# A change to a kernel

A Trainium2 kernel in raw Bass. Each change is traced through the code before it is run; then its result is given, and at the end why.

## The inputs

The reference program's inputs, by name, type and shape:

~~~text
x: float32 [8, 100, 512]
ctx_1024: float32 [8, 722, 512]
mask_BxS2_bk0: bool [8, 722]
L0_ffn_gate: float32 [512, 16]
L0_ffn_W1: float32 [16, 512, 1024]
L0_ffn_b1: float32 [16, 1024]
L0_ffn_W2: float32 [16, 1024, 512]
L0_ffn_b2: float32 [16, 512]
L1_xattn_ln_x_g: float32 [512]
L1_xattn_ln_x_b: float32 [512]
L1_xattn_ln_l_g: float32 [512]
L1_xattn_ln_l_b: float32 [512]
L1_xattn_q_gamma: float32 [64]
L1_xattn_k_gamma: float32 [64]
L1_xattn_W_q: float32 [512, 512]
L1_xattn_W_kv: float32 [512, 1024]
L1_xattn_W_out: float32 [512, 512]
L1_xattn_b_out: float32 [512]
L1_ffn_Wg: float32 [4, 512]
L1_ffn_bg: float32 [4]
L1_ffn_Wi: float32 [2048, 512]
L1_ffn_Wo: float32 [512, 2048]
L1_ffn_A: float32 [4, 4, 512]
L1_ffn_B: float32 [4, 2048, 4]
~~~

## The kernel

This version passes the check below. Parts that the changes do not touch are left out, as marked.

~~~python
import numpy as np
import concourse.bass as bass
from concourse import mybir
from contextlib import ExitStack
FP32 = mybir.dt.float32
BF16 = mybir.dt.bfloat16
I32 = mybir.dt.int32
U32 = mybir.dt.uint32
ALU = mybir.AluOpType
ACT = mybir.ActivationFunctionType
AX = mybir.AxisListType.X
B, S, D = 8, 100, 512
C = 722
P = 128
KD = D // P
CT = -(-C // P)
# ... lines 17 to 23 stand in the diff
E_N, H = 16, 1024
HJ = H // P
TOPK = 3
SLOT_TILES = B * S * TOPK // P + E_N
XT = B * S
KC = P
NK = KC + S
NG = 3
NTB = SLOT_TILES + NG
BIG = 1e30
EPS = 1e-5
def allocator(nc, ctx):
# ... lines 36 to 40 left out
    def sb(name, shape, dt=FP32):
        return ctx.enter_context(nc.sbuf_tensor(name, shape, dt))
    def pb(name, shape):
        n = 1
        for m in shape[1:]:
            n *= m
        bank = ctx.enter_context(nc.psum_tensor(name, [P, 512], FP32))[0:shape[0], 0:n]
        return bank if len(shape) == 2 else bank.rearrange("p (a b) -> p a b", b=shape[2])
    def sem(name):
        used.append(nc.alloc_semaphore(name))
        return used[-1]
    return sb, pb, sem
def make_linker(eng, sem):
    def link(ins):
        sem[1] += 1
        ins.then_inc(sem[0], 1)
        eng.wait_ge(sem[0], sem[1])
    return link
def distances(nc, io, res):
    ctx = ExitStack()
    with ctx:
        sb, pb, sem = allocator(nc, ctx)
# ... lines 63 to 66 left out
        mv = sb("mv_a", [S, B, 2])
# ... lines 68 to 77 left out
        ds = sb("ds", [P, 2, CT, ST])
        tp = [pb(f"tpa{i}", [P, KD, P]) for i in range(2)]
        pbb = [pb(f"pbb{i}", [P, 512]) for i in range(2)]
        pd = [[pb(f"pd{i}", [P, 512]) for i in range(2)], [t[:, :, :].rearrange("p k s -> p (k s)") for t in tp]]
        pa = [pb(f"pa{i}", [P, CT]) for i in range(2)]
# ... lines 83 to 85 left out
        st_ok, var_ok, rs_ok, xl_ok = sem("st_ok"), sem("var_ok"), sem("rs_ok"), sem("xl_ok")
        tp_ok, xt_ok, xq_ok, bb_mm, bb_ok = sem("tp_ok"), sem("xt_ok"), sem("xq_ok"), sem("bb_mm"), sem("bb_ok")
        aa_ok, pd_ok, d2_ok, ds_ok = sem("aa_ok"), sem("pd_ok"), sem("d2_ok"), sem("ds_ok")
# ... lines 89 to 94 stand in the diff
        flag, one8, runs, pos = sb("flag", [P, B]), sb("one8", [P, B]), sb("runs", [P, B]), res["pos"]
        prk, ptk = pbb[1][:, 400:400 + CT * B], pbb[1][:, 400 + CT * B:400 + 2 * CT * B]
        m0, m_in, lower0, tri_ok, kept_ok, rk_ok = (sem(n) for n in ("m0", "m_in", "lower0", "tri_ok", "kept_ok", "rk_ok"))
        block = ctx.enter_context(nc.Block())
        def keep_ranks(dve, link):
# ... lines 100 to 107 left out
            link(dve.scalar_tensor_tensor(pos[:, :, :], pos[:, :, :], 1.0, kept[:, :, :], ALU.add, ALU.mult))
            link(dve.tensor_scalar(pos[:, :, :], pos[:, :, :], -1.0, None, ALU.add))
            link(dve.tensor_scalar(flag[:, :], off[:, CT, :], float(KC), None, ALU.is_gt))
            link(dve.tensor_tensor_scan(runs[:, :], one8[:, :], flag[:, :], 0.0, ALU.mult, ALU.add))
            dve.tensor_copy(res["flag"][:, 0:B], flag[:, :])
            dve.tensor_scalar(res["flag"][:, B:B + 1], runs[:, B - 1:B], 1.0, None, ALU.is_ge)
            link(dve.tensor_copy(res["runs"][:, 1:B + 1], runs[:, :]))
        def store(act, b):
# ... lines 116 to 130 stand in the diff
            for b in range(B):
                if b >= NCT:
# ... lines 133 to 137 left out
            for b in range(B - NCT - 1, B):
                load_cost(sp, b)
# ... lines 140 to 145 stand in the diff
            pool.affine_select(out=ident[:, :], in_=ident[:, :], compare_op=ALU.not_equal, fill=1.0, base=0,
                               pattern=[[-1, P]], channel_multiplier=1).then_inc(id1, 1)
            pool.memset(lower[:, :], 1.0).then_inc(lower0, 1)
            pool.memset(onesb[:, :], 1.0).then_inc(tri_ok, 1)
            pool.wait_ge(lower0, 1)
            pool.affine_select(out=lower[:, :], in_=lower[:, :], compare_op=ALU.is_gt, fill=0.0, base=0,
                               pattern=[[1, P]], channel_multiplier=-1).then_inc(tri_ok, 1)
            pool.wait_ge(m_in, 16 * CT)
            pool.tensor_copy(kept[:, :, :], mask8[:, :, :]).then_inc(kept_ok, 1)
            pool.memset(ds[:, :, :, 0:PAD], BIG).then_inc(pads_set, 1)
        @block.vector
        def _(dve):
            link = make_linker(dve, res["dve_chain"])
            dve.memset(d2[:, :, :, :], 0.0).then_inc(zf, 1)
            for g in range(B // 2):
# ... lines 161 to 163 left out
                dve.tensor_scalar(rstd[:, bs], mv[:, bs, 1], EPS, None, ALU.add).then_inc(var_ok, 1)
                dve.wait_ge(st_ok, g + 1)
                link(dve.reciprocal(rstd[:, bs], rstd[:, bs]))
                for b in (2 * g, 2 * g + 1):
                    dve.tensor_scalar(xl[:, b, :], x_sb[:, b, :], mv[:, b, 0:1], rstd[:, b:b + 1],
                                      ALU.subtract, ALU.mult).then_inc(xl_ok, 1)
# ... lines 170 to 177 left out
            def squares(b):
                dve.wait_ge(aa_mm, b + 1)
                dve.tensor_copy(aa[:, b * CT:b * CT + CT - 1], pa[b % 2][:, 0:CT - 1])
                dve.tensor_copy(aa[0:CR[-1], b * CT + CT - 1:b * CT + CT], pa[b % 2][0:CR[-1], CT - 1:CT]).then_inc(aa_ok, 1)
# ... lines 182 to 205 left out
        def roots(act, b):
            act.wait_ge(rs_ok, b + 1)
            if b >= 2:
                act.wait_ge(ds_out[b % 2], 32 * (b // 2))
            if b == 0:
                act.wait_ge(pads_set, 1)
            act.activation(ds[:, b % 2, :, PAD:ST], d2[:, b % 2, :, :], ACT.Sqrt).then_inc(ds_ok, 1)
            store(act, b)
        @block.scalar
        def _(act):
            def keep_T(b):
                act.wait_ge(tp_ok, b + 1)
                act.activation(xlT[:, :, b * S:(b + 1) * S], tp[b % 2][:, :, 0:S], ACT.Copy, scale=-2.0).then_inc(xt_ok, 1)
# ... lines 219 to 226 left out
            for n in range(B + 3):
                if n < B:
# ... lines 229 to 231 left out
                    act.activation(cq[n % 2][:, :, :], cT[n % NCT][:, :, :], ACT.Square).then_inc(cq_ok, 1)
                if n == 0:
                    for g in range(2):
                        act.wait_ge(xt_ok, 4 * g + 4)
                        act.activation(xlq[:, :, g * 400:(g + 1) * 400], xlT[:, :, g * 400:(g + 1) * 400], ACT.Square,
                                       scale=0.5).then_inc(xq_ok, 1)
# ... lines 238 to 240 left out
        def _(pe):
# ... lines 242 to 274 left out
            pe.matmul(prk[:, :], lower[:, :], kept[:, :, :].rearrange("p t b -> p (t b)"), start=True, stop=True).then_inc(rk_ok, 1)
# ... lines 276 to 283 left out
                products(n)
def warp(nc, io, res):
# ... lines 286 to 327 stand in the diff
            pool.iota(where[:, :, 0], pattern=[[0, CT]], base=0, channel_multiplier=1,
                      allow_small_or_imprecise_dtypes=True).then_inc(cs, 1)
            pool.iota(where[:, :, 1], pattern=[[1, CT]], base=0, channel_multiplier=0,
                      allow_small_or_imprecise_dtypes=True).then_inc(cs, 1)
            pool.memset(onesw[:, :], 1.0).then_inc(cs, 1)
            pool.iota(base[:, :], pattern=[[C, B]], base=0, channel_multiplier=0,
                      allow_small_or_imprecise_dtypes=True).then_inc(cs, 1)
            pool.wait_ge(cs, 5)
        def select(pool, b):
            if b >= 2:
                pool.wait_ge(idx_mm, b - 1)
            for t in range(CT):
                ins = pool.tensor_scalar(sel[b % 2][:, t, :], slots_row[:, :], pos[:, t, b:b + 1], None, ALU.is_equal)
            ins.then_inc(sel_ok, 1)
# ... lines 342 to 350 left out
        def read_index(act, b):
            act.wait_ge(idx_mm, b + 1)
            act.copy(idxf[:, b:b + 1], pidx[b % 2][:, 0:1])
            act.copy(t128[:, b:b + 1], pidx[b % 2][:, 1:2])
            act.copy(fill[:, b, :], pfil[b % 2][0:S, :]).then_inc(idx_rd, 1)
        def finish_index(pool):
            pool.wait_ge(idx_rd, B)
            pool.tensor_scalar(t128[:, :], t128[:, :], float(P), None, ALU.mult).then_inc(idx_step, 1)
            pool.wait_ge(idx_step, 1)
            pool.tensor_tensor(idxf[:, :], idxf[:, :], t128[:, :], ALU.add).then_inc(idx_step, 1)
            pool.wait_ge(idx_step, 2)
# ... lines 362 to 501 stand in the diff
    link(ins)
    for i in range(n):
        ins = dve.bn_aggr(mv[:, i, :], stats[:, i, :])
    link(ins)
def route(nc, io, res):
    ctx = ExitStack()
    with ctx:
# ... lines 509 to 518 stand in the diff
        prob = sb("prob", [S, B, E_N])
        lmax, lsum = sb("lmax", [S, B]), sb("lsum", [S, B])
# ... lines 521 to 527 left out
        before = sb("before", [S, S])
        tot = sb("tot", [S, B, E_N])
        off = sb("off", [S, B + 1, E_N])
        ntile, tiles_to, one_e = sb("ntile", [S, E_N]), sb("tiles_to", [S, E_N]), sb("one_e", [S, E_N])
        slot = sb("slot", [S, B, E_N])
# ... lines 533 to 539 stand in the diff
        tile0, slot0, token = sb("tile0", [S, NT + 1]), sb("slot0", [S, P]), sb("token", [S, TOPK, B])
        tnum, within, dump = sb("tnum", [S, KB]), sb("within", [S, KB]), sb("dump", [P, 2])
        where_to = sb("where_to", [P, NT])
        ptab = pb("ptab", [P, 3 * NT])
        over_ok, tile_ok, of_ok, in_ok, tab_mm, idx_ok, kept_rows = (sem(n) for n in (
            "over_ok", "tile_ok", "of_ok", "in_ok", "tab_mm", "idx_ok", "kept_rows"))
        px = [pb(f"px{i}", [S, D]) for i in range(2)]
        pt = [pb(f"pt{i}", [P, KD, P]) for i in range(2)]
# ... lines 548 to 554 stand in the diff
        block = ctx.enter_context(nc.Block())
# ... lines 556 to 565 stand in the diff
                sp.wait_ge(xn_ok, b + 1)
                sp.dma_start(res["sum_d"][b * S:(b + 1) * S, :], x_sb[:, b, :]).then_inc(kept_rows, 16)
                sp.dma_start(res["xn_d"][b * S:(b + 1) * S, :], xn[:, b, :]).then_inc(kept_rows, 16)
            sp.wait_ge(kept_rows, 32 * B)
        @block.gpsimd
        def _(pool):
            pool.iota(iota_e[:, :], pattern=[[1, E_N]], base=0, channel_multiplier=0,
# ... lines 573 to 575 left out
            pool.affine_select(out=before[:, :], in_=before[:, :], compare_op=ALU.is_gt, fill=0.0, base=0,
                               pattern=[[1, S]], channel_multiplier=-1).then_inc(cs_ok, 1)
# ... lines 578 to 590 left out
            pool.tensor_tensor(of_tile[:, :, 0, :], over[:, :, 0:NT], over[:, :, 1:NT + 1], ALU.subtract).then_inc(tile_ok, 1)
            pool.wait_ge(tile_ok, 1)
            pool.tensor_tensor(of_tile[:, :, 1, :], of_tile[:, :, 0, :],
                               token[:, :, :].rearrange("p k b -> p (k b)").unsqueeze(2).broadcast_to([S, KB, NT]), ALU.mult).then_inc(of_ok, 1)
            pool.tensor_tensor(of_tile[:, :, 2, :], of_tile[:, :, 0, :],
                               res["gates"][:, :, :].rearrange("p k b -> p (k b)").unsqueeze(2).broadcast_to([S, KB, NT]), ALU.mult).then_inc(of_ok, 1)
            pool.wait_ge(idx_ok, 1)
            pool.wait_ge(kept_rows, 32 * B)
            for i in range(NG):
                pool.indirect_dma_start(out=res["xg_sb"][:, i, :], out_offset=None, in_=res["xn_d"],
                                        in_offset=bass.IndirectOffsetOnAxis(ap=res["gidx"][:, i:i + 1], axis=0)).then_inc(res["xg_in"][i], 16)
        @block.tensor
        def _(pe):
# ... lines 604 to 618 left out
            def logits(b):
                if b == 0:
                    pe.wait_ge(gate_in, 16)
# ... lines 622 to 650 left out
        def _(dve):
            link = make_linker(dve, res["dve_chain"])
            dve.memset(one_e[:, :], 1.0)
            def widen(b):
                n, m = b * CT, b % NPF * CT
                dve.wait_ge(path_in[b], 32)
                if b >= NPF:
                    dve.wait_ge(px_ok, b - NPF + 1)
                dve.tensor_copy(pathf[:, m:m + CT - 1, :], pathb[:, n:n + CT - 1, :])
                dve.tensor_copy(pathf[0:CR[-1], m + CT - 1, :], pathb[0:CR[-1], n + CT - 1, :]).then_inc(pathf_ok, 1)
# ... lines 661 to 667 left out
            for b in range(B):
# ... lines 669 to 675 left out
                dve.tensor_scalar(rstd[:, b:b + 1], mv[:, b, 1:2], EPS, None, ALU.add).then_inc(var_ok, 1)
                dve.wait_ge(st_ok, b + 1)
                link(dve.reciprocal(rstd[:, b:b + 1], rstd[:, b:b + 1]))
                dve.tensor_scalar(xn[:, b, :], x_sb[:, b, :], mv[:, b, 0:1], rstd[:, b:b + 1], ALU.subtract, ALU.mult).then_inc(xn_ok, 1)
# ... lines 680 to 741 left out
INNER, HEADS, DH = 512, 8, 64
NKD = C + S
def experts(nc, io, res):
    ctx = ExitStack()
    with ctx:
        sb, pb, sem = allocator(nc, ctx)
# ... lines 748 to 754 left out
        stats, mv = sb("stats_e", [S, 2, B, 6]), sb("mv_e", [S, 2, B, 2])
# ... lines 756 to 762 left out
        ph = [bank[:, 0:P] for bank in banks]
        py = pb("py", [P, D])
# ... lines 765 to 781 left out
        def _(sp):
            def bias(e, u):
# ... lines 784 to 844 left out
        def _(act):
# ... lines 846 to 850 left out
            with act.Fori(0, E_N - 1, 2) as e:
                for u in range(2):
                    t0, t1 = tiles_of(act, e + u)
                    with act.Fori(t0, t1) as w:
                        for j in range(HJ):
                            act.wait_ge(h_mm, 8 * w + j + 1)
                            act.activation(hT[:, j, :], ph[j % NH][:, :], ACT.Relu,
                                           bias=b1[:, bass.ds((e + u) * HJ + j, 1)]).then_inc(relu_ok, 1)
# ... lines 859 to 878 left out
            dve.tensor_scalar(kb[:, :, 0:KC], res["fill"][:, :, :], -BIG, BIG, ALU.mult, ALU.add)
# ... lines 880 to 951 left out
def attend(nc, io, res):
    ctx = ExitStack()
    with ctx:
        sb, pb, sem = allocator(nc, ctx)
        ident, rows, lat = res["ident"], res["rows_k"], res["lat"]
# ... lines 957 to 974 left out
        least = [sb(f"least{u}", [S, HEADS]) for u in range(2)]
# ... lines 976 to 995 left out
        LAT = KC
# ... lines 997 to 1004 left out
        def product(pe, n, idx):
            c0, c1 = (LAT, NK) if idx in (0, 1, 3) else (0, KC)
# ... lines 1007 to 1020 left out
        def scores(pe, b, u, h):
            pe.wait_ge(least_ok, 8 * b + h + 1)
            lo = DH * (h % 2)
# ... lines 1024 to 1124 left out
        def _(act):
# ... lines 1126 to 1135 left out
            def prepare(n, u, i):
                first = isinstance(n, int) and n == 0
                if i == 1:
                    act.wait_ge(t_mm, 6 * n + 2)
                    for k in range(KD):
                        ins = act.activation(lnT[:, k, LAT:NK], bt[:, k * P:k * P + S], ACT.Identity,
                                             scale=vec[:, 2, k:k + 1], bias=vec[:, 3, k:k + 1])
# ... lines 1143 to 1280 left out
def attend_full(nc, io, res):
# ... lines 1282 to 1287 left out
    with ctx:
        sb, pb, sem = allocator(nc, ctx)
# ... lines 1290 to 1292 left out
        stats, mv, rstd = sb("stats_d", [P, CT, 6]), sb("mv_d", [P, CT, 2]), sb("rstd_d", [P, CT])
        spare = [res["tiles"][:, B + i * NT:B + (i + 1) * NT, :] for i in range(3)]
        rows = spare[0]
# ... lines 1296 to 1300 left out
        bias = sb("bias_d", [S, NKD])
# ... lines 1302 to 1304 left out
        low, least, total, rtot = sb("low_d", [S, 2]), sb("least_d", [S, 1]), sb("total_d", [S, HEADS]), sb("rtot_d", [S, HEADS])
# ... lines 1306 to 1329 left out
        def _(pe):
            def body(b, r):
# ... lines 1332 to 1336 left out
                def turned(dst, src, rr):
# ... lines 1338 to 1357 left out
                for h in range(HEADS):
                    lo, c, hd = DH * (h % 2), h // 2, slice(h * DH, (h + 1) * DH)
# ... lines 1360 to 1398 left out
        def _(dve):
# ... lines 1400 to 1403 left out
            def body(b, r):
# ... lines 1405 to 1474 left out
                for h in range(HEADS):
                    take()
                    for i, bank in enumerate((b0, b1)):
                        dve.tensor_tensor_reduce(out=sc[:, i * HALF:(i + 1) * HALF], in0=bank[0:S, 0:HALF], in1=bias[:, i * HALF:(i + 1) * HALF],
                                                 scale=1.0, scalar=3e38, op0=ALU.add, op1=ALU.min, accum_out=low[:, i:i + 1])
# ... lines 1480 to 1507 left out
def feed_forward(nc, io, res):
    ctx = ExitStack()
    with ctx:
        sb, pb, sem = allocator(nc, ctx)
        x_sb, ident, ones = res["x"], res["ident"], res["ones"]
        Wi, WoT = res["Wmem"][:, :].rearrange("p (k f) -> p k f", f=F), sb("WoT", [P, FJ, D])
# ... lines 1514 to 1516 left out
        stats, mv, rstd = sb("stats_f", [S, B, 6]), sb("mv_f", [S, B, 2]), sb("rstd_f", [S, B])
        xn = sb("xn_f", [S, B, D])
# ... lines 1519 to 1538 left out
        turned = [bx] * 4 + bank + [bx]
# ... lines 1540 to 1592 left out
        def _(pe):
# ... lines 1594 to 1633 left out
            def base(i):
# ... lines 1635 to 1644 left out
            def down(i):
# ... lines 1646 to 1679 left out
        def _(dve):
            link = make_linker(dve, res["dve_chain"])
            for g in range(0, B, 2):
# ... lines 1683 to 1687 left out
                dve.tensor_scalar(rstd[:, g:g + 2], mv[:, g:g + 2, 1], EPS, None, ALU.add).then_inc(var_ok, 1)
                dve.wait_ge(root_ok, g // 2 + 1)
                link(dve.reciprocal(rstd[:, g:g + 2], rstd[:, g:g + 2]))
                for b in two:
                    dve.tensor_scalar(xn[:, b, :], x_sb[:, b, :], mv[:, b, 0:1], rstd[:, b:b + 1], ALU.subtract, ALU.mult).then_inc(xn_ok, 1)
# ... lines 1693 to 1699 left out
            dve.tensor_tensor(sc4, sc4, lmax[:, :].unsqueeze(2).broadcast_to([S, B, E_L]), ALU.subtract).then_inc(sub_ok, 1)
# ... lines 1701 to 1728 left out
            for i in range(4):
# ... lines 1730 to 1732 left out
                dve.tensor_tensor(wdiag[i % 2][:, :, :], ident[0:S, 0:S].unsqueeze(1).broadcast_to([S, B // 2, S]),
                                  top[:, g * B // 2:(g + 1) * B // 2, k:k + 1].broadcast_to([S, B // 2, S]), ALU.mult).then_inc(rep_ok, 1)
# ... lines 1735 to 1738 left out
            def weigh(i, k):
# ... lines 1740 to 1743 left out
                dve.scalar_tensor_tensor((h1, h2)[k][i % 2][:, :], bank[i % NBK][:, 0:NT4], 0.0, wb[k][:, g * NT4:(g + 1) * NT4],
                                         ALU.max, ALU.mult).then_inc((read1, read2)[k], 1)
# ... lines 1746 to 1749 left out
            def finish(b):
                dve.wait_ge(back_mm, b + 1)
                dve.tensor_tensor(x_sb[:, b, :], x_sb[:, b, :], turned[b][0:S, :], ALU.add).then_inc(acc_rd, 1)
# ... lines 1753 to 1765 left out
def build(nc, io, scratch):
    ctx = ExitStack()
    with ctx:
        sb, pb, sem = allocator(nc, ctx)
        res = dict(scratch)
# ... lines 1771 to 1776 left out
        res["fill"] = sb("fill", [S, B, KC], BF16)
        res["xg_sb"] = sb("xg_sb", [P, NG, D])
        res["Wmem"] = sb("Wmem", [P, 2 * KD * H])
        res["W_first"] = res["Wmem"][:, 0:KD * H].rearrange("p (k h) -> p k h", h=H)
        res["W_second"] = res["Wmem"][:, KD * H:2 * KD * H].rearrange("p (j d) -> p j d", d=D)
        res["w1_in"], res["w2_in"] = [sem(f"w1_in{u}") for u in range(2)], [sem(f"w2_in{u}") for u in range(2)]
        res["xg_in"] = [sem(f"xg_in{i}") for i in range(NG)]
        res["table"] = sb("table", [S, E_N + 2], I32)
# ... lines 1785 to 1795 stand in the diff
        res["rows_k"] = sb("rows_k", [P, B, D])
        res["kbias"] = sb("kbias", [S, B, NK])
        res["att"] = sb("att", [P, B, D])
        with ExitStack() as attn:
            def at(name, shape):
                return attn.enter_context(nc.sbuf_tensor(name, shape, FP32))
# ... lines 1802 to 1811 left out
def kernel(**inputs):
# ... lines 1813 to 1817 left out
    ctx_rows = _np.ascontiguousarray(inputs["ctx_1024"])
    arrays = {"x": _np.ascontiguousarray(inputs["x"]), "ctx": ctx_rows,
# ... lines 1820 to 1834 left out
              "ctxT": _np.ascontiguousarray(ctx_rows.transpose(0, 2, 1))}
    io = {n: nc.dram_tensor("in_" + n, a.shape, _mybir.dt.from_np(a.dtype), kind="ExternalInput").ap() for n, a in arrays.items()}
    io["out"] = nc.dram_tensor("out", (8, 100, 512), FP32, kind="ExternalOutput").ap()
# ... lines 1838 to 1844 stand in the diff
~~~

## The check

Each version is built for the chip and then run in the instruction-level simulator with its race detector on. The run must end, and the outputs must be finite and agree with the reference within bounds. A version can fail by a data race, a semaphore race, a deadlock, NaN or inf, wrong values, a read of memory that it has not written, or a refusal by the build. The simulator fills memory that was never written with NaN and refuses most reads of bytes that still belong to an earlier tile.

## Change 1, to the kernel above

~~~diff
--- before.py
+++ after.py
@@ -17,7 +17,7 @@
 CR = [min(P, C - P * t) for t in range(CT)]
 NB = P // B
 BL = -(-C // NB)
-SK = 2
+SK = 1
 ST = S + SK * (NB - 1)
 PAD = ST - S
 CP = NB * BL
@@ -89,6 +89,8 @@
         ds_out = [sem(f"ds_out{i}") for i in range(2)]
         zf, pads_set = sem("zf"), sem("pads_set")
         TPT = 3
+        below = sb("below", [CP - C, B, ST])
+        below_set, below_out = sem("below_set"), sem("below_out")
         mask8, kept = sb("mask8", [P, CT, B], mybir.dt.uint8), sb("kept", [P, CT, B], BF16)
         lower, onesb = sb("lower", [P, P], BF16), sb("onesb", [P, P], BF16)
         tot, off = sb("tot_k", [P, CT, B]), sb("off_k", [P, CT + 1, B])
@@ -116,15 +118,19 @@
             act.wait_ge(ds_ok, b + 1)
             act.dma_start(res["dist"][b, 0:P * (CT - 1), :].rearrange("(t p) j -> p t j", p=P),
                          ds[:, b % 2, 0:CT - 1, :]).then_inc(ds_out[b % 2], 16)
-            act.dma_start(res["dist"][b, P * (CT - 1):CP, :], ds[0:CP - P * (CT - 1), b % 2, CT - 1, :]).then_inc(ds_out[b % 2], 16)
+            act.dma_start(res["dist"][b, P * (CT - 1):C, :], ds[0:CR[-1], b % 2, CT - 1, :]).then_inc(ds_out[b % 2], 16)
         def load_cost(sp, b):
             sp.wait_ge(ds_out[b % 2], 32 * (b // 2 + 1))
             blocks = bass.AP(tensor=res["dist"].tensor, offset=b * CP * ST + PAD, ap=[[BL * ST - SK, NB], [1, BL * ST]])
-            sp.dma_start(res["cost_mem"][b:P:B, 0:BL * ST], blocks).then_inc(res["c_in"], 16)
+            if b == 0:
+                sp.wait_ge(below_out, 16)
+            sp.dma_start(res["cost_mem"][b * NB:(b + 1) * NB, 0:BL * ST], blocks).then_inc(res["c_in"], 16)
         @block.sync
         def _(sp):
             for g in range(B // 2):
                 sp.dma_start(x_sb[:, 2 * g:2 * g + 2, :], io["x"][2 * g:2 * g + 2].rearrange("b s d -> s b d")).then_inc(x_in[g], 16)
+            sp.wait_ge(below_set, 1)
+            sp.dma_start(res["dist"][:, C:CP, :].rearrange("b r s -> r b s"), below[:, :, :]).then_inc(below_out, 16)
             sp.wait_ge(m0, 1)
             for t in range(CT):
                 sp.dma_start(mask8[0:CR[t], t, :], io["maskT"][t * P:t * P + CR[t], :]).then_inc(m_in, 16)
@@ -140,6 +146,7 @@
         @block.gpsimd
         def _(pool):
             pool.memset(mask8[:, :, :], 0).then_inc(m0, 1)
+            pool.memset(below[:, :, :], BIG).then_inc(below_set, 1)
             pool.memset(ident[:, :], 0.0).then_inc(id0, 1)
             pool.memset(ones[:, :], 1.0).then_inc(on, 1)
             pool.wait_ge(id0, 1)
@@ -286,42 +293,80 @@
     ctx = ExitStack()
     with ctx:
         sb, pb, sem = allocator(nc, ctx)
-        cost_mem, cost = res["cost_mem"], res["cost"]
-        path = cost_mem[:, 0:(BL + 2) * ST // 2].bitcast(BF16).rearrange("p (a s) -> p a s", s=ST)
-        rise = cost_mem[:, (BL + 2) * ST // 2:(BL + 2) * ST].bitcast(BF16).rearrange("p (a s) -> p a s", s=ST)
-        reach_mem = sb("reach_mem", [P, (BL + 2) * ST])
-        reach = reach_mem[:, 0:(BL + 1) * (ST + 1)].rearrange("p (a s) -> p a s", s=ST + 1)
-        UP = (BL + 1) * (ST + 1)
-        reach_up = res["Wmem"][:, 0:UP].rearrange("p (a s) -> p a s", s=ST + 1)
-        path_down = reach_up[:, :, :].rearrange("p a s -> p (a s)")[:, 0:BL * ST // 2 + 1].bitcast(BF16)[:, 0:BL * ST].rearrange("p (a s) -> p a s", s=ST)
-        step_min = sb("step_min", [P, BL])
-        lastrow = sb("lastrow", [P, 1])
-        down = sb("down", [P, P])
-        up = sb("up", [P, P], BF16)
-        move = reach_mem[:, 0:(BL + 2) * ST // 2].bitcast(BF16).rearrange("p (a s) -> p a s", s=ST)
-        CH = ST // 2
-        late = res["ctx_rows"][:, (B - 1) * CT:B * CT, :].rearrange("p t d -> p (t d)")
-        best = late[:, 0:BL * CH].rearrange("p (a s) -> p a s", s=CH)
-        moved = sem("moved")
-        diag = res["Wmem"][:, UP:UP + BL * CH // 2].bitcast(BF16).rearrange("p (a s) -> p a s", s=CH)
-        flow = sb("flow", [P, BL + 2], BF16)
-        into = sb("into", [P, BL + 1], BF16)
-        ph = [pb(f"ph{i}", [P, 512]) for i in range(4)]
-        c_in, k_set, k2_set = res["c_in"], sem("k_set"), sem("k2_set")
-        scanned, handed, scanned_r, handed_r = sem("scanned"), sem("handed"), sem("scanned_r"), sem("handed_r")
-        least, flowed, summed = sem("least"), sem("flowed"), sem("summed")
-        p_out = sem("p_out")
-        ctx_rows, rows_in = res["ctx_rows"], sem("rows_in")
-        turned, row_out = sem("turned"), sem("row_out")
-        last_rows = C - (NB - 1) * BL
-        U = len(ph)
-        pos, fill = res["pos"], res["fill"]
+        ctx_rows, pos, fill = res["ctx_rows"], res["pos"], res["fill"]
+        rowwise = res["cost_mem"][:, 0:BL * ST].rearrange("p (a s) -> p s a", s=ST)
+        cost = res["Wmem"][:, 0:ST * BL].rearrange("p (s a) -> p s a", a=BL)
+        reach = res["reach_mem"][:, 0:(ST + 1) * (BL + 1)].rearrange("p (s a) -> p s a", a=BL + 1)
+        NC, NO = 2 * BL + 1, 2 * BL + 2
+        late = ctx_rows[:, (B - 2) * CT:B * CT, :].rearrange("p t d -> p (t d)")
+        code = late[:, 0:ST * NC // 2 + 1].bitcast(BF16)[:, 0:ST * NC].rearrange("p (s c) -> p s c", c=NC)
+        walk = res["cost_mem"][:, 0:ST * NO // 2].bitcast(BF16).rearrange("p (s c) -> p s c", c=NO)
+        enter = sb("enter", [P, NC], BF16)
+        path = res["path_sb"]
+        CW, W0, WN = 15, ST * BL, 15 * BL
+        diag_left, up_lower = [[res["Wmem"][:, W0 + (2 * i + j) * WN:W0 + (2 * i + j + 1) * WN].rearrange("p (s a) -> p s a", a=BL)
+                                for i in range(2)] for j in range(2)]
+        lower = ctx_rows[:, (B - 4) * CT:(B - 2) * CT, :].rearrange("p t d -> p (t d)")[:, 0:ST * BL].rearrange("p (s a) -> p s a", a=BL)
+        LEFT_CODE, FLOOR = -7.0, -9.0
+        OWN = 6
+        own_low, own_left, own_off = (sb("own_low", [P, OWN, BL]), sb("own_left", [P, OWN, BL], BF16), sb("own_off", [P, OWN, BL], BF16))
+        seed = sb("seed", [P, 1])
+        one, minus2, minus3, tiny, lastrow = (sb(n, [P, w]) for n, w in (("one", 1), ("minus2", 1), ("minus3", 1), ("tiny", 1), ("lastrow", B)))
         sel = [res["xg_sb"][:, i, 0:CT * KC // 2].bitcast(BF16).rearrange("p (t c) -> p t c", c=KC) for i in range(2)]
         slots_row, where, onesw = sb("slots_row", [P, KC]), sb("where", [P, CT, 2], BF16), sb("onesw", [P, P], BF16)
         idxf, t128, base = sb("idxf", [P, B]), sb("t128", [P, B]), sb("base_k", [P, B])
         pidx, pfil = [pb(f"pidx{i}", [P, 2]) for i in range(2)], [pb(f"pfil{i}", [P, KC]) for i in range(2)]
+        c_in, rows_in = res["c_in"], sem("rows_in")
+        edge0, edge_ok, const_ok = sem("edge0"), sem("edge_ok"), sem("const_ok")
+        cost_ok, least, handed, scanned = sem("cost_ok"), sem("least"), sem("handed"), sem("scanned")
+        differ, signs, mixed, kind, kind_rd, code_ok = (sem(n) for n in ("differ", "signs", "mixed", "kind", "kind_rd", "code_ok"))
+        act_step = [sem("act_step"), 0]
+        entered, handed_r, scanned_r, walked, path_ok = (sem(n) for n in ("entered", "handed_r", "scanned_r", "walked", "path_ok"))
         cs, sel_ok, idx_mm, idx_rd, idx_step = sem("cs_k"), sem("sel_ok"), sem("idx_mm"), sem("idx_rd"), sem("idx_step")
+        p_out = [sem(f"p_out{b}") for b in range(B)]
+        last_rows = C - (NB - 1) * BL
+        assert last_rows < BL
         block = ctx.enter_context(nc.Block())
+        turns = [(0, 4), (4, 16)] + [(q, min(q + 16, ST)) for q in range(16, ST, 16)]
+        chunks = [(q, q + CW) for q in range(0, 6 * CW, CW)] + [(6 * CW, 102), (102, ST - OWN)]
+        own = (ST - OWN, ST)
+        copies = [(99, ST), (83, 99), (67, 83), (51, 67), (35, 51), (19, 35), (7, 19), (2, 7), (0, 2)]
+        from_above = [(i - 1) % NB + NB * (i // NB) for i in range(32)]
+        from_below = [(i + 1) % NB + NB * (i // NB) for i in range(32)]
+        def subtract(pool, i):
+            q0, q1 = chunks[i]
+            w, u = q1 - q0, i % 2
+            pool.wait_ge(scanned, q1)
+            if i >= 2:
+                pool.wait_ge(code_ok, i - 1)
+                pool.wait_ge(kind_rd, i - 1)
+            pool.tensor_tensor(diag_left[u][:, 0:w, :], reach[:, q0:q1, 0:BL], reach[:, q0:q1, 1:BL + 1], ALU.subtract).then_inc(differ, 1)
+            pool.tensor_tensor(up_lower[u][:, 0:w, :], reach[:, q0 + 1:q1 + 1, 0:BL], lower[:, q0:q1, :], ALU.subtract).then_inc(differ, 1)
+        def mix(pool, i):
+            w, u = chunks[i][1] - chunks[i][0], i % 2
+            pool.wait_ge(signs, i + 1)
+            pool.tensor_tensor(up_lower[u][:, 0:w, :], up_lower[u][:, 0:w, :], diag_left[u][:, 0:w, :], ALU.subtract).then_inc(mixed, 1)
+        def last_code(pool, i):
+            (q0, q1), u = chunks[i], i % 2
+            pool.wait_ge(kind, i + 1)
+            pool.tensor_scalar(code[:, q0:q1, NC - 1], up_lower[u][:, 0:q1 - q0, 0], 2.0, None, ALU.is_lt).then_inc(kind_rd, 1)
+        def take_signs(act, link, i):
+            w, u = chunks[i][1] - chunks[i][0], i % 2
+            x, y = diag_left[u][:, 0:w, :], up_lower[u][:, 0:w, :]
+            act.wait_ge(differ, 2 * i + 2)
+            link(act.activation(y, y, ACT.Sign))
+            act.activation(x, x, ACT.Sign, bias=tiny[:, 0:1])
+            act.activation(y, y, ACT.Copy, scale=4.0).then_inc(signs, 1)
+        def take_kind(act, link, i):
+            (q0, q1), u = chunks[i], i % 2
+            y = up_lower[u][:, 0:q1 - q0, :]
+            act.wait_ge(mixed, i + 1)
+            link(act.activation(y, y, ACT.Relu))
+            link(act.activation(y, y, ACT.Abs, bias=minus3[:, 0:1]))
+            act.activation(y, y, ACT.Square, bias=minus2[:, 0:1]).then_inc(kind, 1)
+            act.wait_ge(kind, i + 1)
+            act.activation(code[:, q0:q1, NC - 2:0:-2], y, ACT.Identity, scale=-2.0, bias=one[:, 0:1])
+            act.activation(code[:, q0:q1, NC - 3:1:-2], y[:, :, 1:BL], ACT.Identity, scale=1.0, bias=minus2[:, 0:1]).then_inc(code_ok, 1)
         def keep_constants(pool):
             pool.iota(slots_row[:, :], pattern=[[1, KC]], base=0, channel_multiplier=0,
                       allow_small_or_imprecise_dtypes=True).then_inc(cs, 1)
@@ -362,140 +407,130 @@
             pool.tensor_tensor(idxf[:, :], idxf[:, :], base[:, :], ALU.add).then_inc(idx_step, 1)
             pool.wait_ge(idx_step, 3)
             pool.tensor_copy(res["idx_k"][:, :], idxf[:, :])
-        def turn_rows(eng, copy, rows):
-            eng.wait_ge(scanned, SK + 2 * (ST - SK))
-            for a in rows:
-                copy(reach_up[:, BL - a, :], reach[:, a, :]).then_inc(turned, 1)
-        def moves(dve, c, link):
-            cd, cu, cl = reach_up[:, 1:BL + 1, c:c + CH], reach_up[:, 1:BL + 1, c + 1:c + CH + 1], reach_up[:, 0:BL, c:c + CH]
-            mv, rs = move[:, 1:BL + 1, c:c + CH], rise[:, 1:BL + 1, c:c + CH]
-            dve.tensor_tensor(mv, cl, cu, ALU.is_lt)
-            link(dve.tensor_tensor(best[:, :, :], cu, cl, ALU.min))
-            link(dve.tensor_tensor(diag[:, :, :], cd, best[:, :, :], ALU.is_le))
-            link(dve.tensor_tensor(mv, mv, diag[:, :, :], ALU.is_gt))
-            link(dve.tensor_tensor(mv, mv, diag[:, :, :], ALU.subtract))
-            link(dve.tensor_scalar(rs, mv, 0.0, None, ALU.is_equal))
-        def rows_out(eng, copy, rows):
-            eng.wait_ge(scanned_r, ST)
-            for a in rows:
-                copy(path_down[:, a, :], path[:, BL - a, :]).then_inc(row_out, 1)
         @block.sync
         def _(sp):
             for b in range(B):
-                if b == B - 1:
-                    sp.wait_ge(moved, 1)
+                if b == B - 4:
+                    sp.wait_ge(scanned, ST)
+                    sp.wait_ge(code_ok, len(chunks))
+                if b == B - 2:
+                    sp.wait_ge(scanned_r, ST)
                 sp.dma_start(ctx_rows[:, b * CT:b * CT + CT - 1, :],
                              io["ctx"][b, 0:P * (CT - 1), :].rearrange("(t p) d -> p t d", p=P)).then_inc(rows_in, 16)
                 sp.dma_start(ctx_rows[0:CR[-1], b * CT + CT - 1, :], io["ctx"][b, P * (CT - 1):C, :]).then_inc(rows_in, 16)
-            sp.wait_ge(row_out, BL)
-            for k in range(NB):
-                r = BL if k < NB - 1 else last_rows
-                sp.dma_start(res["path"][:, k * BL:k * BL + r, :],
-                             path_down[k * B:(k + 1) * B, 0:r, SK * k:SK * k + S]).then_inc(p_out, 16)
-            sp.wait_ge(p_out, 16 * NB)
+            for b in range(B):
+                sp.wait_ge(p_out[b], 16)
+                sp.dma_start(res["pathb"][:, b * CT:b * CT + CT - 1, :],
+                             res["path"][b, 0:P * (CT - 1), PAD:ST].rearrange("(t p) j -> p t j", p=P)).then_inc(res["path_in"][b], 16)
+                sp.dma_start(res["pathb"][0:CR[-1], b * CT + CT - 1, :], res["path"][b, P * (CT - 1):C, PAD:ST]).then_inc(res["path_in"][b], 16)
             sp.wait_ge(rows_in, 32 * B)
         @block.gpsimd
         def _(pool):
-            pool.memset(reach[:, 0, 0:SK + 1], BIG).then_inc(k_set, 1)
-            pool.memset(reach[:, 1:BL + 1, 0], BIG).then_inc(k_set, 1)
-            pool.memset(down[:, :], 0.0).then_inc(k_set, 1)
-            pool.memset(up[:, :], 0.0).then_inc(k_set, 1)
-            pool.memset(lastrow[:, :], 0.0).then_inc(k_set, 1)
-            pool.wait_ge(k_set, 5)
-            pool.affine_select(out=lastrow[:, :], in_=lastrow[:, :], compare_op=ALU.is_gt, fill=1.0, base=P - B,
-                               pattern=[[0, 1]], channel_multiplier=-1).then_inc(k2_set, 1)
-            pool.memset(reach[0:B, 0, 0:1], 0.0).then_inc(k2_set, 1)
-            pool.affine_select(out=down[:, :], in_=down[:, :], compare_op=ALU.not_equal, fill=1.0, base=B,
-                               pattern=[[-1, P]], channel_multiplier=1).then_inc(k2_set, 1)
-            pool.wait_ge(k2_set, 3)
-            pool.affine_select(out=down[:, :], in_=down[:, :], compare_op=ALU.not_equal, fill=1.0, base=B - P,
-                               pattern=[[-1, P]], channel_multiplier=1).then_inc(k2_set, 1)
-            pool.affine_select(out=up[:, :], in_=up[:, :], compare_op=ALU.not_equal, fill=1.0, base=-B,
-                               pattern=[[-1, P]], channel_multiplier=1).then_inc(k2_set, 1)
+            pool.memset(reach[:, 0, :], BIG).then_inc(edge0, 1)
+            pool.memset(lastrow[:, :], 0.0).then_inc(edge0, 1)
+            pool.memset(one[:, :], 1.0).then_inc(const_ok, 1)
+            pool.memset(minus2[:, :], -2.0).then_inc(const_ok, 1)
+            pool.memset(minus3[:, :], -3.0).then_inc(const_ok, 1)
+            pool.memset(tiny[:, :], -1e-35).then_inc(const_ok, 1)
+            pool.wait_ge(edge0, 2)
+            for b in range(B):
+                pool.affine_select(out=reach[:, 0, 0:1], in_=reach[:, 0, 0:1], compare_op=ALU.not_equal, fill=0.0, base=-NB * b,
+                                   pattern=[[0, 1]], channel_multiplier=1).then_inc(edge_ok, 1)
+                pool.wait_ge(edge_ok, b + 1)
+            for b in range(B):
+                pool.affine_select(out=lastrow[:, b:b + 1], in_=lastrow[:, b:b + 1], compare_op=ALU.not_equal, fill=1.0,
+                                   base=-(NB * b + NB - 1), pattern=[[0, 1]], channel_multiplier=1).then_inc(edge0, 1)
+            pool.memset(code[:, :, 0:1], -1.0).then_inc(const_ok, 1)
             keep_constants(pool)
-            select(pool, 0)
-            select(pool, 1)
-            turn_rows(pool, pool.tensor_copy, range(1, BL + 1, 8))
-            for b in range(2, B):
+            subtract(pool, 0)
+            for i in range(len(chunks)):
+                mix(pool, i)
+                if i + 1 < len(chunks):
+                    subtract(pool, i + 1)
+                last_code(pool, i)
+            for b in range(B):
                 select(pool, b)
             finish_index(pool)
-            rows_out(pool, pool.tensor_copy, range(1, BL, 8))
         @block.scalar
         def _(act):
-            turn_rows(act, act.copy, [a for a in range(0, BL + 1, 3) if a % 8 != 1])
-            for b in range(B):
-                read_index(act, b)
-            rows_out(act, act.copy, [a for a in range(0, BL, 3) if a % 8 != 1])
-        def col(a):
-            return a.rearrange("p a o -> p (a o)")
+            link = make_linker(act, act_step)
+            act.wait_ge(c_in, 16 * B)
+            act.wait_ge(const_ok, 5)
+            for s0, s1 in turns[0:3]:
+                act.copy(cost[:, s0:s1, :], rowwise[:, s0:s1, :]).then_inc(cost_ok, 1)
+            for i in range(len(chunks)):
+                if i + 3 < len(turns):
+                    s0, s1 = turns[i + 3]
+                    act.copy(cost[:, s0:s1, :], rowwise[:, s0:s1, :]).then_inc(cost_ok, 1)
+                take_signs(act, link, i)
+                take_kind(act, link, i)
+            assert len(turns) <= len(chunks) + 3
+            for i, (q0, q1) in enumerate(copies):
+                act.wait_ge(scanned_r, ST - q0)
+                act.copy(path[:, :, q0:q1].rearrange("p a s -> p s a"), walk[:, q0:q1, NC - 2:0:-2]).then_inc(path_ok, 1)
+                for b in (2 * i, 2 * i + 1):
+                    if b < B and i < B // 2:
+                        read_index(act, b)
+            act.wait_ge(path_ok, len(copies))
+            for b in range(B):
+                blocks = bass.AP(tensor=res["path"].tensor, offset=b * CP * ST + PAD, ap=[[BL * ST - SK, NB], [1, BL * ST - SK]])
+                act.dma_start(blocks, path[b * NB:(b + 1) * NB, :, :].rearrange("p a s -> p (a s)")[:, 0:BL * ST - SK]).then_inc(p_out[b], 16)
         @block.tensor
         def _(pe):
-            pe.wait_ge(k2_set, 5)
-            def hand(s, u):
-                pe.wait_ge(scanned, min(s + 1, SK) + 2 * max(0, s + 1 - SK))
-                pe.matmul(ph[u][:, 0:1], down[:, :], reach[:, BL, s + 1:s + 2], start=True, stop=True).then_inc(handed, 1)
-            for s in range(ST - SK):
-                hand(s, s % U)
             pe.wait_ge(cs, 5)
             for b in range(B):
                 choose(pe, b)
-            def hand_back(n, s, u):
-                pe.wait_ge(scanned_r, n + 1)
-                pe.matmul(ph[u][:, 0:1], up[:, :], path[:, BL + 1, s:s + 1], start=True, stop=True).then_inc(handed_r, 1)
-            for n in range(ST - SK):
-                hand_back(n, ST - 1 - n, n % U)
         @block.vector
         def _(dve):
             link = make_linker(dve, res["dve_chain"])
-            dve.wait_ge(k2_set, 5)
-            dve.wait_ge(c_in, 16 * B)
-            assert last_rows < BL
-            def step(s, u):
+            dve.memset(enter[:, :], FLOOR)
+            dve.wait_ge(edge_ok, B)
+            dve.wait_ge(const_ok, 5)
+            for s in range(ST):
                 if s:
-                    dve.wait_ge(scanned, min(s, SK) + 2 * max(0, s - SK))
-                dve.tensor_tensor(step_min[:, :], col(reach[:, 1:BL + 1, s:s + 1]),
-                                  col(reach[:, 0:BL, s:s + 1]), ALU.min).then_inc(least, 1)
-                if u is not None:
-                    dve.wait_ge(handed, s - SK + 1)
-                    dve.tensor_copy(reach[:, 0, s + 1:s + 2], ph[u][:, 0:1]).then_inc(scanned, 1)
+                    dve.wait_ge(scanned, s)
+                dve.tensor_tensor(lower[:, s, :], reach[:, s, 1:BL + 1], reach[:, s, 0:BL], ALU.min).then_inc(least, 1)
+                dve.stream_shuffle(reach[:, s + 1, 0:1], reach[:, s, BL:BL + 1], from_above).then_inc(handed, 1)
+                for i, (s0, s1) in enumerate(turns):
+                    if s == s0:
+                        dve.wait_ge(cost_ok, i + 1)
                 dve.wait_ge(least, s + 1)
-                dve.tensor_tensor_scan(col(reach[:, 1:BL + 1, s + 1:s + 2]), step_min[:, :],
-                                       col(cost[:, :, s:s + 1]), reach[:, 0, s + 1:s + 2] if u is None else ph[u][:, 0:1],
+                dve.wait_ge(handed, s + 1)
+                dve.tensor_tensor_scan(reach[:, s + 1, 1:BL + 1], lower[:, s, :], cost[:, s, :], reach[:, s + 1, 0:1],
                                        ALU.min, ALU.add).then_inc(scanned, 1)
-            for s in range(SK):
-                step(s, None)
-            for s in range(SK, ST):
-                step(s, (s - SK) % U)
-            turn_rows(dve, dve.tensor_copy, [a for a in range(BL + 1) if a % 3 and a % 8 != 1])
-            dve.memset(path[:, 0, :], 0.0)
-            dve.memset(rise[:, 0, :], 1.0)
-            dve.memset(rise[:, BL + 1, :], 0.0)
-            dve.wait_ge(turned, BL + 1)
-            dve.memset(move[:, 0, :], 0.0)
-            link(dve.memset(move[:, BL + 1, :], 0.0))
-            for c in range(0, ST, CH):
-                moves(dve, c, link)
-            seed = dve.memset(into[:, :], 0.0)
-            link(seed)
-            dve.sem_inc(moved, 1)
-            link(dve.tensor_copy(into[:, BL - last_rows:BL - last_rows + 1], lastrow[:, 0:1]))
-            def back(n, s, u):
+            q0, q1 = own
+            up, lf, dg = reach[:, q0 + 1:q1 + 1, 0:BL], reach[:, q0:q1, 1:BL + 1], reach[:, q0:q1, 0:BL]
+            lo, le, od = own_low[:, :, :], own_left[:, :, :], own_off[:, :, :]
+            dve.wait_ge(scanned, ST)
+            dve.tensor_tensor(lo, up, lf, ALU.min)
+            link(dve.tensor_tensor(le, lf, up, ALU.is_lt))
+            dve.tensor_scalar(le, le, 3.0, 1.0, ALU.mult, ALU.add)
+            link(dve.tensor_tensor(od, lo, dg, ALU.is_lt))
+            link(dve.tensor_tensor(od, le, od, ALU.mult))
+            dve.tensor_scalar(code[:, q0:q1, NC - 2:0:-2], od, -2.0, 1.0, ALU.mult, ALU.add)
+            dve.tensor_scalar(code[:, q0:q1, NC - 3:1:-2], od[:, :, 1:BL], -2.0, None, ALU.add)
+            dve.tensor_scalar(code[:, q0:q1, NC - 1], od[:, :, 0], 2.0, None, ALU.is_lt)
+            dve.memset(enter[:, 0:NC - 1:2], 0.0)
+            dve.memset(walk[:, ST - 1, 0:1], 0.0)
+            dve.wait_ge(edge0, 2 + B)
+            link(dve.tensor_reduce(seed[:, :], lastrow[:, :], AX, ALU.add))
+            r = 2 * (BL - last_rows)
+            link(dve.tensor_copy(enter[:, r:r + 1], seed[:, :]))
+            for n in range(ST):
+                q = ST - 1 - n
                 if n:
                     dve.wait_ge(scanned_r, n)
-                    dve.tensor_tensor(flow[:, :], col(move[:, :, s + 1:s + 2]), col(path[:, :, s + 1:s + 2]),
-                                      ALU.mult).then_inc(flowed, 1)
-                    dve.wait_ge(flowed, n)
-                    dve.tensor_tensor(into[:, :], flow[:, 1:BL + 2], flow[:, 0:BL + 1], ALU.subtract).then_inc(summed, 1)
-                    dve.wait_ge(summed, n)
-                if u is not None:
-                    dve.wait_ge(handed_r, n - SK + 1)
-                dve.tensor_tensor_scan(col(path[:, 1:BL + 2, s:s + 1]), col(rise[:, 0:BL + 1, s:s + 1]), into[:, :],
-                                       0.0 if u is None else ph[u][:, 0:1], ALU.mult, ALU.max).then_inc(scanned_r, 1)
-            for n in range(SK):
-                back(n, ST - 1 - n, None)
-            for n in range(SK, ST):
-                back(n, ST - 1 - n, (n - SK) % U)
-            rows_out(dve, dve.tensor_copy, [a for a in range(BL) if a % 3 and a % 8 != 1])
+                    dve.scalar_tensor_tensor(enter[:, 0:NC - 1:2], walk[:, q + 1, 2:NO:2], LEFT_CODE, walk[:, q + 1, 0:NO - 2:2],
+                                             ALU.is_equal, ALU.max).then_inc(entered, 1)
+                    dve.stream_shuffle(walk[:, q, 0:1], walk[:, q + 1, NO - 1:NO], from_below).then_inc(handed_r, 1)
+                    dve.wait_ge(entered, n)
+                    dve.wait_ge(handed_r, n)
+                for i, (c0, c1) in enumerate(chunks):
+                    if q == c1 - 1:
+                        dve.wait_ge(code_ok, i + 1)
+                        dve.wait_ge(kind_rd, i + 1)
+                dve.tensor_tensor_scan(walk[:, q, 1:NO], code[:, q, :], enter[:, :], walk[:, q, 0:1],
+                                       ALU.mult, ALU.max).then_inc(scanned_r, 1)
 def layernorm_stats(link, dve, src, stats, mv, n):
     for i in range(n):
         ins = dve.bn_stats(stats[:, i, :], src[:, i, :])
@@ -509,10 +544,10 @@
         sb, pb, sem = allocator(nc, ctx)
         x_sb, ctx_rows, ident, ones = res["x"], res["ctx_rows"], res["ident"], res["ones"]
         NPF = 2
-        pathb = res["cost_mem"][:, 0:B * CT * S // 2].bitcast(BF16).rearrange("p (t s) -> p t s", s=S)
-        pathf = sb("pathf", [P, NPF * CT, S])
+        pathb = res["pathb"]
+        pathf = res["cost_mem"][:, B * D:B * D + NPF * CT * S].rearrange("p (t s) -> p t s", s=S)
         gate_w = sb("gate_w", [P, KD, E_N])
-        xn = sb("xn", [S, B, D])
+        xn = res["cost_mem"][0:S, 0:B * D].rearrange("p (b d) -> p b d", d=D)
         stats, mv, rstd = sb("stats_c", [S, B, 6]), sb("mv_c", [S, B, 2]), sb("rstd_c", [S, B])
         xnT = [res["xg_sb"][:, i, 0:KD * S].rearrange("p (k s) -> p k s", k=KD) for i in range(2)]
         logit = sb("logit", [S, B, E_N])
@@ -533,7 +568,7 @@
         picked = sb("picked", [S, B, E_N])
         slotf = sb("slotf", [S, TOPK, B])
         KB, NT = TOPK * B, SLOT_TILES
-        in_tile = res["cost_mem"][0:S, B * CT * S // 2:B * CT * S // 2 + KB * P].rearrange("p (i j) -> p i j", j=P)
+        in_tile = res["reach_mem"][0:S, 0:KB * P].rearrange("p (i j) -> p i j", j=P)
         spare = ctx_rows[0:S, :, :].rearrange("p t d -> p (t d)")
         over = spare[:, 0:KB * (NT + 1)].rearrange("p (i t) -> p i t", t=NT + 1)
         of_tile = spare[:, KB * (NT + 1):KB * (4 * NT + 1)].rearrange("p (i c t) -> p i c t", c=3, t=NT)
@@ -548,7 +583,7 @@
         pl = pb("pl", [S, B, E_N])
         prank = pb("prank", [S, B * E_N])
         ptot = pb("ptot", [S, B, E_N])
-        path_in, gate_in = [sem(f"path_in{b}") for b in range(B)], sem("gate_in")
+        path_in, gate_in = res["path_in"], sem("gate_in")
         pathf_ok, px_ok, x_ok, var_ok, st_ok, xn_ok = (sem(n) for n in ("pathf_ok", "px_ok", "x_ok", "var_c", "st_c", "xn_ok"))
         pt_ok, xnT_ok, pl_ok, sub_ok, exp_ok, cs_ok = (sem(n) for n in ("pt_ok", "xnT_ok", "pl_ok", "sub_ok", "exp_ok", "cs_ok"))
         cs0, hot_ok, rank_ok = (sem(n) for n in ("cs0", "hot_ok", "rank_ok"))
@@ -556,10 +591,6 @@
         @block.sync
         def _(sp):
             sp.dma_start(gate_w[:, :, :], io["gate"].rearrange("(k p) e -> p k e", p=P)).then_inc(gate_in, 16)
-            for b in range(B):
-                sp.dma_start(pathb[:, b * CT:b * CT + CT - 1, :],
-                             res["path"][b, 0:P * (CT - 1), :].rearrange("(t p) j -> p t j", p=P)).then_inc(path_in[b], 16)
-                sp.dma_start(pathb[0:CR[-1], b * CT + CT - 1, :], res["path"][b, P * (CT - 1):C, :]).then_inc(path_in[b], 16)
             sp.dma_start(res["W_first"], io["W1"][0].rearrange("(k p) h -> p k h", p=P)).then_inc(res["w1_in"][0], 16)
             sp.dma_start(res["W_second"], io["W2"][0].rearrange("(j p) d -> p j d", p=P)).then_inc(res["w2_in"][0], 16)
             for b in range(B):
@@ -1785,11 +1816,14 @@
         res["flag"], res["runs"] = sb("flags", [P, B + 1], I32), sb("runs_n", [P, B + 1], I32)
         res["attn_in"], res["vec_in"], res["vec_ok"] = sem("attn_in"), sem("vec_in"), sem("vec_ok")
         res["c_in"] = sem("c_in")
+        res["path_in"] = [sem(f"path_in{b}") for b in range(B)]
         res["dve_chain"] = [sem("dve_chain"), 0]
         with ExitStack() as rows:
-            res["cost_mem"] = rows.enter_context(nc.sbuf_tensor("cost_mem", [P, (BL + 2) * ST], FP32))
-            res["cost"] = res["cost_mem"][:, 0:BL * ST].rearrange("p (a s) -> p a s", s=ST)
+            res["cost_mem"] = rows.enter_context(nc.sbuf_tensor("cost_mem", [P, (BL + 1) * ST], FP32))
             distances(nc, io, res)
+            res["reach_mem"] = rows.enter_context(nc.sbuf_tensor("reach_mem", [P, (ST + 1) * (BL + 1)], FP32))
+            res["path_sb"] = res["reach_mem"][:, 0:BL * ST // 2].bitcast(BF16).rearrange("p (a s) -> p a s", s=ST)
+            res["pathb"] = res["reach_mem"][:, BL * ST // 2:BL * ST // 2 + B * CT * S // 2].bitcast(BF16).rearrange("p (t s) -> p t s", s=S)
             res["ctx_rows"] = rows.enter_context(nc.sbuf_tensor("ctx_rows", [P, B * CT, D], FP32))
             warp(nc, io, res)
             route(nc, io, res)
@@ -1838,7 +1872,7 @@
     sc = {"dist": nc.dram_tensor("dist", (8, CP, ST), FP32, kind="Internal").ap(),
           "xn_d": nc.dram_tensor("xn_d", (XT, D), FP32, kind="Internal").ap(),
           "sum_d": nc.dram_tensor("sum_d", (XT + P, D), FP32, kind="Internal").ap(),
-          "path": nc.dram_tensor("path", (8, 722, 100), BF16, kind="Internal").ap()}
+          "path": nc.dram_tensor("path", (8, CP, ST), BF16, kind="Internal").ap()}
     build(nc, io, sc)
     r = _run(nc, [{"in_" + n: a for n, a in arrays.items()}], core_ids=[0])
     return r.results[0]["out"]
~~~

### Trace

1. Hunks in order.
- `SK` 2→1: ST=115, PAD=15, BL=46, NB=16, CP=736.
- `distances`: `below` [14,8,115], `below_set`, `below_out`; `store` stops at row C; `load_cost` puts block k of batch b in partition 16b+k.
- `warp`: `reach`, `cost`, `lower`, `code`, `walk`, `path` are views of `reach_mem`, `Wmem`, `ctx_rows` and `cost_mem`; PE handoffs become `stream_shuffle`; Pool and ACT build move codes; path DMAs use `p_out[b]` and `path_in[b]`.
- `route`: `pathb`, `pathf`, `xn`, `in_tile` are aliased; its path loads are removed.
- `build` and `kernel`: `path_in`, `reach_mem`, `path_sb`, and DRAM `path` as (8,736,115).

2. Does the DRAM staging stay in bounds and written? The last read for b is 15+15·5289+5289=84639, and CP·ST=84640, so it ends on the last element. Rows 722..735 come only from `below`. Pool sets it, sp waits `below_set`, and `load_cost` for b=0 waits `below_out` 16. The calls in lines 133–137 are left out; given b=0 first on sp, later loads follow that wait.

3. Skew: block k, step s reads column PAD+s−k, so j=s−k. For s<k it is the pad; past j=99 it runs into the next row's pad; both are BIG. The row above block k at step s is the last row of block k−1 at step s−1. That is `reach[:, s + 1, 0:1]` from `reach[:, s, BL:BL+1]` under `from_above` (1→0, 16→31). Block 0 receives row 735 of block 15, at least BIG because of `below`. Start cells are 0 at partitions 16b. Sums of BIG remain near 1e32, so no infinity.

4. Forward synchronisation: at s=0, `edge_ok` 8 and `const_ok` 5 (four constants plus `code` column 0) are waited. `lower` raises `least`, the shuffle raises `handed`, and the scan waits for both at s+1. s=50 waits `scanned` 50, s=114 waits 114. Cost turns are (0,4),(4,16),(16,32)…(112,115), nine in all. ACT copies three first, then one in each of chunks 0 to 5, so all nine arrive. Chunk i needs `scanned` 15(i+1), less than the columns already supplied (48 at i=0). No cycle there.

5. View sizes in words. `walk` 115·94/2=5405, and `cost_mem` is 47·115=5405. `code` 5348 of 6144. `lower` 5290 of 6144. `Wmem` 5290+4·690=8050 of 8192. `reach` 116·47=5452, and path plus `pathb` 2645+2400=5045. All fit. Space: `distances` gains 3680 B and loses 3340 from `cost_mem` and 720 from `ds`; `route` gains 21808 B and loses 4800, 16384 and 3340. Neither grows.

6. Are the ACT codes the same moves? x=dg−lf with a tiny negative bias gives ±1, ties −1. y=up−min(lf,dg) gives −4,0,4. y−x is −5, −3 or −1 for up, 1 or 5 for diagonal, 3 for left. Relu, |·−3|, (·−2)² turn these into up 1, diagonal 0, left 4. The `own` code gives le 1 or 4 times `lo<dg`, the same values. Ties agree with the old `is_le` and `is_lt`.

7. Does the backward scan follow them? Row a is `walk` index 91−2a. Value 1 times 1−2·od is 1, −1 or −7. The next factor od−2 gives −2, 1 or −14, so only up passes on; others fall to `enter`. At q the `enter` index 90−2a takes left from `walk[q+1,92-2a]==-7` and diagonal from `walk[q+1,90-2a]`. Across blocks, `code[92]` yields 1 for diagonal, −1 for up, 0 for left; `code[0]`=−1 turns up into a visit, and diagonal enters one step later. The skew matches. Seed: r=28 is 90−2·31, row 31=last_rows−1, at q=114, j=99 in block 15. Correct.

8. Chunk buffers on Pool and ACT: `subtract(2)` waits `code_ok` 1 and `kind_rd` 1; both come from chunk 0, whose `last_code` precedes it on Pool. The last, i=7, waits 6 and 6. The unlinked Sign on x precedes the Copy carrying `signs`; the Trainium skill states ScalarE's queue is strict FIFO, so the later completion covers it. The two ACT writes of a chunk precede `code_ok` likewise, and Pool writes a different column.

9. Reuse: could `walk` overwrite cost rows still being copied? Its first write follows the DVE wait for `cost_ok` 9, so no. Could `path` overwrite `reach`? ACT copies after all eight chunks, whose `differ` waits cover the Pool reads, and after `scanned_r` 16, which covers the `own` reads. The sp load for b=4 waits `scanned` and `code_ok` 8, freeing `lower`; b=6 waits `scanned_r` 115, freeing `code`.

10. DVE neighbours in `own`: `lo` is unlinked, but `le` follows it and is waited; `le`'s rescale is followed by linked `od`. The code writes precede the linked `tensor_reduce`. `enter` is rewritten only after `scanned_r` n. All entries 0..93 of `walk` are written, `walk[114,0]` by memset.

11. Path out: destination blocks step 5289 with length 5289, so each address is named once. The dropped element, for k<15, belongs to the next block's run; for k=15 it is row 735. Copies begin with (99,115) at `scanned_r` 16 and end with (0,2) at 115. sp waits `p_out[b]`; `pathb` loads raise `path_in[b]` to 32, which `widen` waits.

12. Removed waits: sp's `p_out` total becomes per batch, and `c_in` moves to ACT. `xn` ends at word 4096, where `pathf` begins, ending at 5296. `in_tile` (0..3072) overlaps `pathb` from 2645. Its writers are left out; the name and its neighbours `within` and `slot0` suggest slot data, made after every batch's logits and so after `widen`.

13. New operands: the Trainium skill allows a [P,1] scalar in any 1-, 2- or 4-byte dtype, so bf16 `walk[:, q, 0:1]` as initial value is legal. Shuffles stay within 32 partitions. Negative-step slices such as `NC - 2:0:-2` give 46 elements, matching.

14. Nothing fails on the printed lines. The riskiest access is `path` over `reach`, closed by `act.wait_ge(differ, 2 * i + 2)` preceding every copy; the remaining doubt is `in_tile` and builder acceptance of slices and shuffles. Forecast: the version should pass.

Verdict before the run: it passes the check (chance of passing: 80 in 100).

### Result

The version passed the check. It also gave the right result on a Trainium2 chip.

## Why change 1 passed

A near version failed with a data race:

~~~text
RaceCondition: Single-core race (core 0)
READ(ctx_rows) without proper synchronization with prior op WRITE(ctx_rows) which is Pool instruction #76, but this READ is only synchronized with Pool instructions through #75.
Prior Instruction I-1000 :  PL TensorScalarPtr wait:S[kind]>=8 out=[dt.bfloat16@ctx_rows_set+46442:[[49152, 128], [93, 7]]] in=[dt.float32@Wmem_set+7360:[[8192, 128], [46, 7]], 2] op0=AluOpType.is_lt reverse0=False op1=AluOpType.bypass reverse1=False apply_transpose=False is_tensor_scalar_addr=False is_scalar_tensor_tensor=False is_tensor_tensor_scan=False negate_second_output=False  update:S[kind_rd]++1
[cut]
~~~

From that version to this one:

~~~diff
--- before.py
+++ after.py
@@ -412,4 +412,5 @@
             for b in range(B):
                 if b == B - 4:
+                    sp.wait_ge(scanned, ST)
                     sp.wait_ge(code_ok, len(chunks))
                 if b == B - 2:
@@ -485,4 +486,5 @@
             dve.memset(enter[:, :], FLOOR)
             dve.wait_ge(edge_ok, B)
+            dve.wait_ge(const_ok, 5)
             for s in range(ST):
                 if s:
@@ -527,4 +529,5 @@
                     if q == c1 - 1:
                         dve.wait_ge(code_ok, i + 1)
+                        dve.wait_ge(kind_rd, i + 1)
                 dve.tensor_tensor_scan(walk[:, q, 1:NO], code[:, q, :], enter[:, :], walk[:, q, 0:1],
                                        ALU.mult, ALU.max).then_inc(scanned_r, 1)
~~~

The weak place is column `NC - 1` of `code`. For the first 109 columns, ACT fills the other move columns and raises `code_ok`, while Pool fills `NC - 1` in `last_code` and raises `kind_rd`. Both start from `kind`, so `code_ok` says nothing about Pool's write. The backward scan on DVE reads `code[:, q, :]`, both parts, and therefore needs both waits: `dve.wait_ge(code_ok, i + 1)` and `dve.wait_ge(kind_rd, i + 1)`.

The near version lacked the second. The diff also adds `sp.wait_ge(scanned, ST)` and `dve.wait_ge(const_ok, 5)`, but neither orders this Pool write before a DVE read, and the message does not speak of them. The message names the Pool write with `wait:S[kind]>=8`, seven columns of stride 93 at offset 46442. Less 36864, the start of `late` in bf16 elements, that is 9578 = 102·93 + 92: `code[:, 102:109, 92]`, chunk 7, which the walk enters first, at q=108. The reader is cut from the message; it is likely that DVE scan, since the only other printed touch of those bytes in `warp`, the sp load, is a write. Being ordered through Pool #75 only fits too: #75 is likely `mix` of chunk 7, which `code_ok` covers through `mixed`.

The rule: engines run independently and only semaphores order them, so every producer of a read that runs on another engine must be covered by some wait, directly or through another engine's semaphore. The Trainium skill's big-picture page states the first half, and the message shows the second.

The trace in hindsight. The forecast was right, but no step tested the access that mattered. Step 8 came nearest: "Pool writes a different column" closes the write against ACT's writes, yet the DVE wait on `kind_rd` before the scan is never quoted. Step 14 calls `path` over `reach` the riskiest access; that reuse is closed, but the near version broke on `code`.

Step 4 is false in "Chunk i needs `scanned` 15(i+1)": that holds for chunks 0 to 5 only; chunks 6 and 7 need 102 and 109, not 105 and 120. All 115 cost columns are supplied by then, so no cycle follows.

Step 12 rested on left-out writers of `in_tile` and a guess from names. The pass settles that overlap for the checker, and also the slice and shuffle legality of step 13.

To carry over. When a buffer is filled by two engines from one common signal, check that each reader waits on both producers' semaphores, directly or through another engine's semaphore, since one producer's count does not cover the other's write unless that producer had itself waited for it.
